# A change to a kernel

A Trainium2 kernel in raw Bass. Each change is traced through the code before it is run; then its result is given, and at the end why.

## The inputs

From the reference program:

~~~python
kernel_name = 'mk_seq_preln_d2_jaxref_r8_9b059a'
~~~

The reference program's inputs, by name, type and shape:

~~~text
L0_attn_x: bfloat16 [1, 2048, 256]
L0_attn_W_qkv: bfloat16 [256, 768]
L0_attn_b_qkv: bfloat16 [768]
L0_attn_W_out: bfloat16 [256, 256]
L0_attn_b_out: bfloat16 [256]
L0_ffn_router_w: float32 [2048, 256]
L0_ffn_router_b: float32 [2048]
L0_ffn_expert_w: float32 [8, 256, 256]
L0_ffn_expert_b: float32 [8, 256]
L1_attn_d_kv_w: float32 [64, 256]
L1_attn_d_kv_b: float32 [64]
L1_attn_u_k_w: float32 [2048, 64]
L1_attn_u_k_b: float32 [2048]
L1_attn_u_v_w: float32 [2048, 64]
L1_attn_u_v_b: float32 [2048]
L1_attn_d_q_w: float32 [64, 256]
L1_attn_d_q_b: float32 [64]
L1_attn_u_q_w: float32 [2048, 64]
L1_attn_u_q_b: float32 [2048]
L1_attn_qr_w: float32 [1024, 64]
L1_attn_qr_b: float32 [1024]
L1_attn_out_w: float32 [256, 2048]
L1_attn_out_b: float32 [256]
L1_ffn_SU_ug: float32 [256]
L1_ffn_SU_dp: float32 [1024]
L1_ffn_Wscale_ug: float32 [2048]
L1_ffn_Wscale_dp: float32 [256]
L1_ffn_W_up: float32 [1024, 256]
L1_ffn_W_gate: float32 [1024, 256]
L1_ffn_W_down: float32 [256, 1024]
~~~

## The kernel

This version passes the check below. Parts that the changes do not touch are left out, as marked.

~~~python
from contextlib import ExitStack
import concourse.bass as bass
from concourse import mybir
F32 = mybir.dt.float32
BF16 = mybir.dt.bfloat16
ACT = mybir.ActivationFunctionType
ALU = mybir.AluOpType
AX_X = mybir.AxisListType.X
P = 128
BANK = 512
EPS = 1e-5
MASKED = -1e30
class Signal:
    def __init__(self, sem):
        self.sem, self.n, self.trip, self.per = sem, 0, None, 0
    def by(self, ins, step=1):
        ins.then_inc(self.sem, step)
        self.n += step
        return self.n
    def lift(self, eng):
        eng.sem_inc(self.sem, 1)
        self.n += 1
    def wait(self, eng, n=None):
        n = self.n if n is None else n
        eng.wait_ge(self.sem, n if self.trip is None else self.trip * self.per + n)
    def enter(self, trip, per):
        self.trip, self.per, self.start = trip, per, self.n
    def leave(self, trips):
        assert self.n - self.start == self.per, (self.n - self.start, self.per)
        self.n, self.trip = self.start + trips * self.per, None
def decoder_two_layers(nc, x_in, wqk, bqk, wv, bv, wout, bout, rwT, rb, ewT, eb,
                       dlatT, blat, uq, uk, bq, uv, buv, qr1T, qr2T, br1, br2, outwT, outb,
                       su_ug, su_dp, ws_ug, ws_dp, wupT, wgateT, wdownT,
                       c_ident, c_mask, c_had, c_cos, c_sin, out):
    T, D = x_in.shape[1], x_in.shape[2]
    NT, KD, NB = T // P, D // P, T // BANK
    NH = wqk.shape[1]
    HD = 16
    E, O = 8, D
    C = 64
    DH = 128
    INTER = wupT.shape[1]
    NI = INTER // P
    pe, dve, act, pool, sp = nc.tensor, nc.vector, nc.scalar, nc.gpsimd, nc.sync
    top = ExitStack()
    def sb(ctx, name, shape, dt=F32):
        return ctx.enter_context(nc.sbuf_tensor(name, shape, dt))
    def signal(name):
        return Signal(top.enter_context(nc.semaphore(name)))
    with top:
        psS = top.enter_context(nc.psum_tensor("psS", [P, 4 * BANK], F32))
        psT = [top.enter_context(nc.psum_tensor(f"psT{i}", [P, BANK], F32)) for i in range(2)]
        psO = top.enter_context(nc.psum_tensor("psO", [P, BANK], F32))
        psP = top.enter_context(nc.psum_tensor("psP", [P, BANK], F32))
        psTb = [t[:, :].bitcast(BF16) for t in psT]
        s_load0, s_load1, s_load2, s_load3 = (signal(f"s_load{i}") for i in range(4))
        s_store = signal("s_store")
        s_dve = signal("s_dve")
        s_actc = signal("s_actc")
        s_pool = signal("s_pool")
# ... lines 61 to 63 left out
        s_mm = signal("s_mm")
        s_ev = signal("s_ev")
        s_eva = signal("s_eva")
        s_sc = signal("s_sc")
        s_nm = signal("s_nm")
        s_exp = signal("s_exp")
        s_tr = signal("s_tr")
        s_te = signal("s_te")
        s_tea = signal("s_tea")
        s_pv = signal("s_pv")
        s_on = signal("s_on")
# ... lines 75 to 80 left out
        for sig in (s_sc, s_tr, s_pv):
            sig.lift(pe)
        for sig in (s_nm, s_on, s_te):
            sig.lift(dve)
        for sig in (s_exp, s_tea):
            sig.lift(act)
        s_pool.lift(pool)
        def link(ins):
            s_dve.by(ins)
            s_dve.wait(dve)
        def load(sig, dst, src, eng=None):
            sig.by((eng or sp).dma_start(dst, src), 16)
        def broadcast(src):
            return src.partition_broadcast(P)
        ident = sb(top, "ident", [P, P])
        identb = sb(top, "identb", [P, P], BF16)
        x1 = sb(top, "x1", [P, NT, D], BF16)
        x2 = sb(top, "x2", [P, NT, D])
# ... lines 99 to 101 left out
        load(s_load0, ident[:, :], c_ident)
        def layernorm(x, h):
            for t in range(NT):
                ins = dve.bn_stats(stats[:, t, :], x[:, t, :])
            link(ins)
            for t in range(NT):
                ins = dve.bn_aggr(mv[:, t, :], stats[:, t, :])
            link(ins)
            s_ln.by(dve.tensor_scalar(rstd[:, :], mv[:, :, 1], EPS, None, ALU.add))
            s_ln.wait(act)
            s_sq.by(act.activation(rstd[:, :], rstd[:, :], ACT.Sqrt))
            s_sq.wait(dve)
            link(dve.reciprocal(rstd[:, :], rstd[:, :]))
            for t in range(NT):
                s_h.by(dve.tensor_scalar(h[:, t, :], x[:, t, :], mv[:, t, 0:1], rstd[:, t:t + 1],
                                         ALU.subtract, ALU.mult))
        def to_features(h, hT, idn, dt):
            per = 4 if dt == F32 else 8
            first = s_h.n - NT
            jobs = [(t, k) for k in range(KD) for t in range(NT)]
            freed = [(s_ev, s_ev.n), (s_eva, s_eva.n)]
            for g in range(len(jobs) // per):
                bank = psT[g % 2][:, :] if dt == F32 else psTb[g % 2]
                freed[g % 2][0].wait(pe, freed[g % 2][1])
                for n, (t, k) in enumerate(jobs[g * per:(g + 1) * per]):
                    s_h.wait(pe, first + t + 1)
                    ins = pe.transpose(bank[:, n * P:(n + 1) * P], h[:, t, k * P:(k + 1) * P], idn)
                s_mm.by(ins)
                t0, k0 = jobs[g * per]
                dst = hT[:, k0, t0 * P:(t0 + per) * P]
                if g % 2:
                    s_mm.wait(act)
                    freed[1] = (s_eva, s_eva.by(act.copy(dst, bank[:, 0:per * P])))
                else:
                    s_mm.wait(dve)
                    freed[0] = (s_ev, s_ev.by(dve.tensor_copy(dst, bank[:, 0:per * P])))
            s_eva.wait(pe)
            s_ev.wait(pe)
        def attend(tiles, per, idn, score, P2, PT, value, width, store):
# ... lines 141 to 160 left out
            def exps(n, banks):
                b = n % 2
                i, keys = tiles[n]
                start = s_exp.n
                s_nm.wait(act)
                if n >= 2:
                    s_tr.wait(act, normed[n - 2][0])
                    s_on.wait(act, normed[n - 2][1])
                else:
                    s_tr.wait(act, self_tr[0])
                for j in range(banks):
                    w = min(BANK, keys - j * BANK)
                    s_exp.by(act.activation(P2[:, b, j * BANK:j * BANK + w], psS[:, j * BANK:j * BANK + w], ACT.Exp,
                                            bias=nmax[:, b:b + 1], scale=1.0, accum_out=den[:, b, j:j + 1]))
                scored[n] = (start, s_exp.n)
            def back(n, middle):
                i, keys = tiles[n]
                b = n % 2
                blocks = keys // P
                groups = [(g, min(per, blocks - g)) for g in range(0, blocks, per)]
                copied = []
                for q, (g0, cnt) in enumerate(groups):
                    s_exp.wait(pe, scored[n][1] if q == 0 else scored[n][0] + 1)
                    bank_free[q % 2][0].wait(pe, bank_free[q % 2][1])
                    bank = psT[q % 2][:, :] if per == 4 else psTb[q % 2]
                    for m in range(cnt):
                        ins = pe.transpose(bank[:, m * P:(m + 1) * P], P2[:, b, (g0 + m) * P:(g0 + m + 1) * P], idn)
                    s_tr.by(ins)
                    dst = PT[:, q, 0:cnt * P]
                    use_act = q in (0, 3) if len(groups) > 1 else True
                    if q == 1:
                        middle()
                    eng = act if use_act else dve
                    s_tr.wait(eng)
                    s_pv.wait(eng, pv_done[0])
                    src = bank[:, 0:cnt * P]
                    if use_act:
                        bank_free[q % 2] = (s_tea, s_tea.by(act.copy(dst, src)))
                    else:
                        bank_free[q % 2] = (s_te, s_te.by(dve.tensor_copy(dst, src)))
                    copied.append(bank_free[q % 2])
                    if q >= 1:
                        sums(n, q - 1, groups, copied)
                if len(groups) == 1:
                    middle()
                sums(n, len(groups) - 1, groups, copied)
                banks = -(-keys // BANK)
                s_exp.wait(dve, scored[n][1])
                link(dve.reduce_sum(rden[:, b:b + 1], den[:, b, 0:banks], AX_X))
                link(dve.reciprocal(rden[:, b:b + 1], rden[:, b:b + 1]))
                s_pv.wait(dve)
                s_on.by(dve.tensor_scalar(store(i), psO[:, b * width:(b + 1) * width], rden[:, b:b + 1], None, ALU.mult))
                normed[n] = (s_tr.n, s_on.n)
                pv_done[0] = s_pv.n
            def sums(n, q, groups, copied):
                g0, cnt = groups[q]
                b = n % 2
                copied[q][0].wait(pe, copied[q][1])
                if q == 0:
                    s_on.wait(pe, on_before[0])
                for m in range(cnt):
                    ins = pe.matmul(psO[:, b * width:(b + 1) * width], PT[:, q, m * P:(m + 1) * P], value(g0 + m),
                                    start=(g0 + m == 0), stop=(g0 + m == groups[-1][0] + groups[-1][1] - 1))
                if q == len(groups) - 1:
                    s_pv.by(ins)
                    on_before[0] = s_on.n + 1
# ... lines 227 to 238 left out
        pmax = sb(top, "pmax", [P, 4])
        nmax = sb(top, "nmax", [P, 2])
        den = sb(top, "den", [P, 2, 4])
        rden = sb(top, "rden", [P, 2])
        with ExitStack() as L:
# ... lines 244 to 259 left out
            PT = sb(L, "PT0", [P, 2, 8 * P], BF16)
# ... lines 261 to 321 left out
                def score(i, j, w):
                    last = (j + 1) * BANK >= (i + 1) * P
                    ins = pe.matmul(psS[:, j * BANK:j * BANK + w], qT[:, i * P:(i + 1) * P],
                                    kT[:, j * BANK:j * BANK + w], start=True, stop=not last)
                    if last:
                        ins = pe.matmul(psS[:, i * P:(i + 1) * P], identb[:, :], maskb[:, :], start=False, stop=True)
                    return ins
# ... lines 329 to 355 left out
        with ExitStack() as L:
            hB = sb(L, "hB", [P, NT, D], BF16)
            hBT = sb(L, "hBT", [P, KD, T], BF16)
            EO = E * O
# ... lines 360 to 373 left out
            def split3(dst, src):
                for s in range(3):
                    link(dve.tensor_copy(dst[s], src))
                    if s < 2:
                        link(dve.tensor_tensor(src, src, dst[s], ALU.subtract))
# ... lines 379 to 389 left out
            def products(bank, t, parts, q, cols):
                for s in range(3):
                    for k in range(KD):
                        pe.matmul(bank, hBT[:, k, t * P:(t + 1) * P], parts[s][:, k, cols],
                                  start=(s == 0 and k == 0), stop=False)
                for s in range(3):
                    ins = pe.matmul(bank, onesb[:, :], b3[s][:, q, cols], start=False, stop=(s == 2))
                return ins
            def logits(t):
                s_lc.wait(pe)
                for j in range(4):
                    s_lg.by(products(psS[:, j * BANK:(j + 1) * BANK], t, rw3, 0, slice(j * BANK, (j + 1) * BANK)))
            def experts(t):
                s_mix.wait(pe)
                for j, bank in enumerate((psT[0], psT[1], psO, psP)):
                    s_ex.by(products(bank[:, :], t, ew3, 1, slice(j * BANK, (j + 1) * BANK)))
            logits(0)
            for t in range(NT):
# ... lines 408 to 425 left out
                s_gap.by(dve.tensor_tensor(gap[:, :], hi4[:, 3, :], lo4[:, 3, :], ALU.subtract))
                s_gap.wait(act)
                act.activation(w12[:, 0, :], gap[:, :], ACT.Sigmoid)
                s_sig.by(act.activation(w12[:, 1, :], gap[:, :], ACT.Sigmoid, scale=-1.0))
# ... lines 430 to 448 left out
        with ExitStack() as L:
            ctx1 = sb(L, "ctx1", [P, NT, NH * C])
            BT = sb(L, "BT", [P, NH // 2, D])
            M = ExitStack()
            latT = sb(M, "latT", [P, T])
            kvtok = sb(M, "kvtok", [P, NT, C])
            blat_s = sb(M, "blat_s", [P, 1])
            with ExitStack() as N:
# ... lines 457 to 459 left out
                outb_s = sb(N, "outb_s", [P, D])
                bout1 = sb(N, "bout1", [P, D])
                hC = sb(N, "hC", [P, NT, D])
                hCT = sb(N, "hCT", [P, KD, T])
# ... lines 464 to 472 left out
                layernorm(x2, hC)
# ... lines 474 to 480 left out
                s_ev.by(dve.tensor_scalar(latT[:, :], psS[:, :], blat_s[:, 0:1], None, ALU.add))
                s_ev.wait(pe)
                for g in range(NT // 4):
                    s_ev.wait(pe)
                    for m in range(4):
                        ins = pe.transpose(psT[0][:, m * P:(m + 1) * P], latT[:, (4 * g + m) * P:(4 * g + m + 1) * P], ident[:, :])
                    s_mm.by(ins)
                    s_mm.wait(dve)
                    s_ev.by(dve.tensor_copy(kvtok[:, 4 * g:4 * g + 4, :],
                                            psT[0][:, :].rearrange("p (m c) -> p m c", c=P)[:, :, C:2 * C]))
                for h in range(NH):
# ... lines 492 to 494 left out
                    s_ev.by(dve.tensor_copy(BT[(h % 2) * C:(h % 2 + 1) * C, h // 2, :], psO[0:C, 0:D]))
# ... lines 496 to 500 left out
                link(dve.tensor_tensor(bout1[:, :], psP[:, 0:D], outb_s[:, :], ALU.add))
                for t in range(NT):
                    ins = dve.tensor_tensor(x2[:, t, :], x2[:, t, :], bout1[:, :], ALU.add)
                link(ins)
                nc.all_engine_barrier()
            uq_a = sb(M, "uq_a", [P, NH, C])
            uk_a = sb(M, "uk_a", [P, NH, C])
            bq_a = sb(M, "bq_a", [P, NH])
            qr1_a = sb(M, "qr1_a", [P, NH, C])
            qr2_a = sb(M, "qr2_a", [P, NH, C])
            br1_a = sb(M, "br1_a", [P, NH])
            br2_a = sb(M, "br2_a", [P, NH])
            cos_s = sb(M, "cos_s", [P, T])
            sin_s = sb(M, "sin_s", [P, T])
            beta = sb(M, "beta", [C, NH])
            uq_h = sb(M, "uq_h", [P, C])
            uk_h = sb(M, "uk_h", [P, C])
            wr1 = sb(M, "wr1", [P, P])
            wr2 = sb(M, "wr2", [P, P])
            fold = sb(M, "fold", [C, C])
            t1 = sb(M, "t1", [P, BANK])
            t2 = sb(M, "t2", [P, BANK])
            qT = sb(M, "qT1", [P, T])
            kT = sb(M, "kT1", [P, T])
            P2 = sb(M, "P21", [P, 2, T])
            PT = sb(M, "PT1", [P, 4, 4 * P])
            load(s_load3, uq_a[:, :, :], uq.rearrange("(h p) n -> p h n", p=P))
            load(s_load3, uk_a[:, :, :], uk.rearrange("(h p) n -> p h n", p=P))
            load(s_load3, bq_a[:, :], bq)
            for half in range(2):
                rows = slice(half * C, (half + 1) * C)
                load(s_load3, qr1_a[rows, :, :], qr1T)
                load(s_load3, qr2_a[rows, :, :], qr2T)
                load(s_load3, br1_a[rows, :], br1)
                load(s_load3, br2_a[rows, :], br2)
            load(s_load3, cos_s[:, :], c_cos)
            load(s_load3, sin_s[:, :], c_sin)
            pool.memset(wr1[:, :], 0.0)
            s_pool.by(pool.memset(wr2[:, :], 0.0))
            s_pool.wait(pool)
            s_load3.wait(pe)
            s_load3.wait(dve)
            s_load3.wait(pool)
            for h in range(NH):
                ins = pe.matmul(psP[0:C, h:h + 1], uk_a[:, h, :], bq_a[:, h:h + 1], start=True, stop=True)
            s_mm.by(ins)
            s_mm.wait(dve)
            dve.tensor_copy(beta[:, :], psP[0:C, 0:NH])
            s_ev.by(dve.tensor_copy(kT[0:C, :], latT[C:2 * C, :]))
            s_ev.wait(dve)
            s_ev.wait(pe)
            SCALE = float(DH + C) ** -0.5
            tiles = [(i, T) for i in range(NT)]
            per_trip = {
                s_sc: NT * NB, s_exp: NT * NB, s_nm: NT, s_pv: NT, s_on: NT, s_dve: 3 * NT,
                s_tr: NT * NB, s_te: NT * NB // 2, s_tea: NT * NB // 2, s_mm: 1 + 3 * NB, s_ev: 1 + 4 * NB, s_pool: 6 + NB,
            }
            with nc.Fori(0, NH) as h:
                for sig, per in per_trip.items():
                    sig.enter(h, per)
                s_mm.wait(pool)
                s_pool.wait(pool)
                one = bass.ds(h, 1)
                flat = lambda a: a.rearrange("p a n -> p (a n)")
                s_pool.by(pool.tensor_copy(uq_h[:, :], flat(uq_a[:, one, :])))
                s_pool.by(pool.tensor_copy(uk_h[:, :], flat(uk_a[:, one, :])))
                for w, src in ((wr1, qr1_a), (wr2, qr2_a)):
                    for half in range(2):
                        rows = slice(half * C, (half + 1) * C)
                        s_pool.wait(pool)
                        s_pool.by(pool.tensor_copy(w[rows, rows], flat(src[rows, one, :])))
                s_pool.wait(pe)
                s_on.wait(pe)
                s_mm.by(pe.matmul(psO[0:C, 0:C], uq_h[:, :], uk_h[:, :], start=True, stop=True))
                s_mm.wait(dve)
                s_ev.by(dve.tensor_copy(fold[:, :], psO[0:C, 0:C]))
                s_ev.wait(pe)
                s_sc.wait(dve)
                folded = s_ev.n
                for j in range(NB):
                    cols = slice(j * BANK, (j + 1) * BANK)
                    s_ev.wait(pe)
                    s_mm.by(pe.matmul(psT[0][:, :], wr1[:, :], latT[:, cols], start=True, stop=True))
                    s_mm.by(pe.matmul(psT[1][:, :], wr2[:, :], latT[:, cols], start=True, stop=True))
                    s_mm.by(pe.matmul(psP[0:C, :], fold[:, :], latT[0:C, cols], start=True, stop=True))
                    s_mm.wait(dve, s_mm.n - 2)
                    s_pool.wait(dve)
                    s_ev.by(dve.scalar_tensor_tensor(out=t1[:, :], in0=psT[0][:, :], scalar=br1_a[:, one],
                                                     in1=cos_s[:, cols], op0=ALU.add, op1=ALU.mult))
                    s_mm.wait(dve, s_mm.n - 1)
                    s_ev.by(dve.scalar_tensor_tensor(out=t2[:, :], in0=psT[1][:, :], scalar=br2_a[:, one],
                                                     in1=sin_s[:, cols], op0=ALU.add, op1=ALU.mult))
                    s_mm.wait(dve)
                    s_ev.by(dve.tensor_scalar(qT[0:C, cols], psP[0:C, :], beta[:, one], SCALE, ALU.add, ALU.mult))
                    s_ev.wait(dve, s_ev.n - 1)
                    s_ev.by(dve.tensor_tensor(qT[C:2 * C, cols], t1[0:C, :], t2[0:C, :], ALU.add))
                    s_ev.wait(pool, s_ev.n - 2)
                    s_pool.wait(pool)
                    if j == 0:
                        s_sc.wait(pool)
                    s_pool.by(pool.tensor_tensor(kT[C:2 * C, cols], t1[C:2 * C, :], t2[C:2 * C, :], ALU.add))
                s_ev.wait(pe)
                s_pool.wait(pe)
                def score(i, j, w):
                    return pe.matmul(psS[:, j * BANK:j * BANK + w], qT[:, i * P:(i + 1) * P],
                                     kT[:, j * BANK:j * BANK + w], start=True, stop=True)
                attend(tiles, 4, ident[:, :], score, P2, PT,
                       lambda m: kvtok[:, m, :], C, lambda i: ctx1[:, i, bass.ds(h * C, C)])
                for sig in per_trip:
                    sig.leave(NH)
            nc.all_engine_barrier()
            M.close()
            with ExitStack() as N:
                cT = sb(N, "cT", [P, NH // 2, P])
                KB = NH // 2
                for t in range(NT):
                    for g in range(KB // 4):
                        s_ev.wait(pe)
                        for m in range(4):
                            ins = pe.transpose(psT[g][:, m * P:(m + 1) * P], ctx1[:, t, (4 * g + m) * P:(4 * g + m + 1) * P], ident[:, :])
                        s_mm.by(ins)
                        s_mm.wait(dve)
                        s_ev.by(dve.tensor_copy(cT[:, 4 * g:4 * g + 4, :], psT[g][:, :].rearrange("p (m c) -> p m c", c=P)))
                    s_ev.wait(pe)
                    for m in range(KB):
                        ins = pe.matmul(psO[:, 0:D], cT[:, m, :], BT[:, m, :], start=(m == 0), stop=(m == KB - 1))
                    s_mm.by(ins)
                    s_mm.wait(dve)
                    s_ev.by(dve.tensor_tensor(x2[:, t, :], x2[:, t, :], psO[:, 0:D], ALU.add))
                s_ev.wait(dve)
                nc.all_engine_barrier()
        with ExitStack() as L:
# ... lines 633 to 656 left out
            s_load4.wait(dve)
            s_load4.wait(act)
            link(dve.tensor_scalar(wsd[:, :], wsd[:, :], float(INTER) ** -0.5, None, ALU.mult))
            def minus(a, b):
                return bin(a & b).count("1") % 2
# ... lines 662 to 716 left out
def kernel(**inputs):
# ... lines 718 to 721 left out
    T, D = a["L0_attn_x"].shape[1:]
    NH, HD, C, DH, E = 16, 16, 64, 128, 8
    lay = {}
# ... lines 725 to 728 left out
    bq, bk = b[0:D].reshape(NH, HD), b[D:2 * D].reshape(NH, HD)
# ... lines 730 to 763 left out
    cos, sin = np.cos(angle), np.sin(angle)
    scale = np.float32((DH + C) ** -0.5)
    cos2, sin2 = np.concatenate([cos, cos]), np.concatenate([-sin, sin])
    lay["cos"] = np.concatenate([cos2 * scale, cos2]).astype(np.float32)
    lay["sin"] = np.concatenate([sin2 * scale, sin2]).astype(np.float32)
    nc = bacc.Bacc("TRN2", target_bir_lowering=False, num_devices=1)
    arrays, args = {}, []
    for name, v in lay.items():
        v = np.ascontiguousarray(v)
        arrays[f"in_{name}"] = v
        args.append(nc.dram_tensor(f"in_{name}", v.shape, mybir.dt.from_np(v.dtype), kind="ExternalInput").ap())
    out = nc.dram_tensor("out_x", (1, T, D), F32, kind="ExternalOutput").ap()
# ... lines 776 to 779 left out
~~~

## The check

Each version is built for the chip and then run in the instruction-level simulator with its race detector on. The run must end, and the outputs must be finite and agree with the reference within bounds. A version can fail by a data race, a semaphore race, a deadlock, NaN or inf, wrong values, a read of memory that it has not written, or a refusal by the build. The simulator fills memory that was never written with NaN and refuses most reads of bytes that still belong to an earlier tile.

## Change 1, to the kernel above

~~~diff
--- before.py
+++ after.py
@@ -3,6 +3,7 @@
 from concourse import mybir
 F32 = mybir.dt.float32
 BF16 = mybir.dt.bfloat16
+F32R = mybir.dt.float32r
 ACT = mybir.ActivationFunctionType
 ALU = mybir.AluOpType
 AX_X = mybir.AxisListType.X
@@ -31,7 +32,7 @@
 def decoder_two_layers(nc, x_in, wqk, bqk, wv, bv, wout, bout, rwT, rb, ewT, eb,
                        dlatT, blat, uq, uk, bq, uv, buv, qr1T, qr2T, br1, br2, outwT, outb,
                        su_ug, su_dp, ws_ug, ws_dp, wupT, wgateT, wdownT,
-                       c_ident, c_mask, c_had, c_cos, c_sin, out):
+                       c_ident, c_mask, c_had, c_trig, out):
     T, D = x_in.shape[1], x_in.shape[2]
     NT, KD, NB = T // P, D // P, T // BANK
     NH = wqk.shape[1]
@@ -94,7 +95,6 @@
             return src.partition_broadcast(P)
         ident = sb(top, "ident", [P, P])
         identb = sb(top, "identb", [P, P], BF16)
-        x1 = sb(top, "x1", [P, NT, D], BF16)
         x2 = sb(top, "x2", [P, NT, D])
         stats = sb(top, "stats", [P, NT, 6])
         mv = sb(top, "mv", [P, NT, 2])
@@ -236,10 +236,12 @@
                     back(n, lambda: exps(n + 1, nb))
                 else:
                     back(n, lambda: None)
+        first_layer = ExitStack()
         pmax = sb(top, "pmax", [P, 4])
         nmax = sb(top, "nmax", [P, 2])
         den = sb(top, "den", [P, 2, 4])
         rden = sb(top, "rden", [P, 2])
+        x1 = sb(first_layer, "x1", [P, NT, D], BF16)
         with ExitStack() as L:
             hA = sb(L, "hA", [P, NT, D], BF16)
             hAT = sb(L, "hAT", [P, KD, T], BF16)
@@ -446,21 +448,32 @@
                 s_mix.by(ins)
             s_mix.wait(dve)
             nc.all_engine_barrier()
+        first_layer.close()
         with ExitStack() as L:
-            ctx1 = sb(L, "ctx1", [P, NT, NH * C])
-            BT = sb(L, "BT", [P, NH // 2, D])
-            M = ExitStack()
-            latT = sb(M, "latT", [P, T])
-            kvtok = sb(M, "kvtok", [P, NT, C])
-            blat_s = sb(M, "blat_s", [P, 1])
+            SLOTS = NH + 1
+            SCALE = float(DH + C) ** -0.5
+            latent, rotary = slice(C, 2 * C), slice(0, C)
+            lat_hi = sb(L, "lat_hi", [P, T], F32R)
+            lat_lo = sb(L, "lat_lo", [P, T], F32R)
+            kv_both = sb(L, "kv_both", [P, NT, 2 * C], F32R)
+            BT = sb(L, "BT", [P, SLOTS, D])
+            fold_hi = sb(L, "fold_hi", [C, SLOTS, C], F32R)
+            fold_lo = sb(L, "fold_lo", [C, SLOTS, C], F32R)
+            beta = sb(L, "beta", [P, SLOTS])
+            qr_hi = [sb(L, f"qr_hi{r}", [P, SLOTS, C], F32R) for r in range(2)]
+            qr_lo = [sb(L, f"qr_lo{r}", [P, SLOTS, C], F32R) for r in range(2)]
+            br = [sb(L, f"br{r}", [P, SLOTS]) for r in range(2)]
+            trig = sb(L, "trig", [P, T])
+            load(s_load3, trig[:, :], c_trig)
+            for r, src in enumerate((br1, br2)):
+                for half in (rotary, latent):
+                    load(s_load3, br[r][half, 0:NH], src)
             with ExitStack() as N:
                 outw_s = sb(N, "outw_s", [P, NH, D])
                 uv_s = sb(N, "uv_s", [P, NH, C])
                 buv_s = sb(N, "buv_s", [P, NH])
                 outb_s = sb(N, "outb_s", [P, D])
-                bout1 = sb(N, "bout1", [P, D])
-                hC = sb(N, "hC", [P, NT, D])
-                hCT = sb(N, "hCT", [P, KD, T])
+                blat_s = sb(N, "blat_s", [P, 1])
                 dlat_s = sb(N, "dlat_s", [P, KD, P])
                 load(s_load2, dlat_s[:, :, :], dlatT.rearrange("(k p) n -> p k n", p=P))
                 load(s_load2, blat_s[:, :], blat)
@@ -470,6 +483,10 @@
                 load(s_load2, outb_s[:, :], broadcast(outb))
                 s_load2.wait(pe)
                 s_load2.wait(dve)
+                hC = sb(N, "hC", [P, NT, D])
+                hCT = sb(N, "hCT", [P, KD, T])
+                latf_s = sb(N, "latf", [P, T])
+                latf = latf_s[:, :]
                 layernorm(x2, hC)
                 to_features(hC, hCT, ident[:, :], F32)
                 for j in range(NB):
@@ -478,157 +495,295 @@
                                         start=(k == 0), stop=(k == KD - 1))
                 s_mm.by(ins)
                 s_mm.wait(dve)
-                s_ev.by(dve.tensor_scalar(latT[:, :], psS[:, :], blat_s[:, 0:1], None, ALU.add))
-                s_ev.wait(pe)
+                link(dve.tensor_scalar(latf, psS[:, :], blat_s[:, 0:1], None, ALU.add))
+                link(dve.tensor_copy(lat_hi[:, :], latf))
+                link(dve.tensor_tensor(lat_lo[:, :], latf, lat_hi[:, :].bitcast(F32), ALU.subtract))
+                s_dve.wait(pe)
                 for g in range(NT // 4):
                     s_ev.wait(pe)
                     for m in range(4):
-                        ins = pe.transpose(psT[0][:, m * P:(m + 1) * P], latT[:, (4 * g + m) * P:(4 * g + m + 1) * P], ident[:, :])
+                        ins = pe.transpose(psT[0][:, m * P:(m + 1) * P], latf[:, (4 * g + m) * P:(4 * g + m + 1) * P], ident[:, :])
                     s_mm.by(ins)
                     s_mm.wait(dve)
-                    s_ev.by(dve.tensor_copy(kvtok[:, 4 * g:4 * g + 4, :],
-                                            psT[0][:, :].rearrange("p (m c) -> p m c", c=P)[:, :, C:2 * C]))
+                    kv = psT[0][:, :].rearrange("p (m c) -> p m c", c=P)[:, :, C:2 * C]
+                    link(dve.tensor_copy(kv_both[:, 4 * g:4 * g + 4, 0:C], kv))
+                    s_ev.by(dve.tensor_tensor(kv_both[:, 4 * g:4 * g + 4, C:2 * C], kv,
+                                              kv_both[:, 4 * g:4 * g + 4, 0:C].bitcast(F32), ALU.subtract))
                 for h in range(NH):
                     s_ev.wait(pe)
                     s_mm.by(pe.matmul(psO[0:C, 0:D], uv_s[:, h, :], outw_s[:, h, :], start=True, stop=True))
                     s_mm.wait(dve)
-                    s_ev.by(dve.tensor_copy(BT[(h % 2) * C:(h % 2 + 1) * C, h // 2, :], psO[0:C, 0:D]))
+                    dve.tensor_copy(BT[0:C, h + 1, :], psO[0:C, 0:D])
+                    s_ev.by(dve.tensor_copy(BT[C:2 * C, h + 1, :], psO[0:C, 0:D]))
+                link(dve.memset(BT[:, 0, :], 0.0))
                 for h in range(NH):
                     ins = pe.matmul(psP[:, 0:D], buv_s[:, h:h + 1].broadcast_to([P, P]), outw_s[:, h, :],
                                     start=(h == 0), stop=(h == NH - 1))
                 s_mm.by(ins)
                 s_mm.wait(dve)
-                link(dve.tensor_tensor(bout1[:, :], psP[:, 0:D], outb_s[:, :], ALU.add))
+                link(dve.tensor_tensor(outb_s[:, :], psP[:, 0:D], outb_s[:, :], ALU.add))
                 for t in range(NT):
-                    ins = dve.tensor_tensor(x2[:, t, :], x2[:, t, :], bout1[:, :], ALU.add)
+                    ins = dve.tensor_tensor(x2[:, t, :], x2[:, t, :], outb_s[:, :], ALU.add)
                 link(ins)
                 nc.all_engine_barrier()
-            uq_a = sb(M, "uq_a", [P, NH, C])
-            uk_a = sb(M, "uk_a", [P, NH, C])
-            bq_a = sb(M, "bq_a", [P, NH])
-            qr1_a = sb(M, "qr1_a", [P, NH, C])
-            qr2_a = sb(M, "qr2_a", [P, NH, C])
-            br1_a = sb(M, "br1_a", [P, NH])
-            br2_a = sb(M, "br2_a", [P, NH])
-            cos_s = sb(M, "cos_s", [P, T])
-            sin_s = sb(M, "sin_s", [P, T])
-            beta = sb(M, "beta", [C, NH])
-            uq_h = sb(M, "uq_h", [P, C])
-            uk_h = sb(M, "uk_h", [P, C])
-            wr1 = sb(M, "wr1", [P, P])
-            wr2 = sb(M, "wr2", [P, P])
-            fold = sb(M, "fold", [C, C])
-            t1 = sb(M, "t1", [P, BANK])
-            t2 = sb(M, "t2", [P, BANK])
-            qT = sb(M, "qT1", [P, T])
-            kT = sb(M, "kT1", [P, T])
-            P2 = sb(M, "P21", [P, 2, T])
-            PT = sb(M, "PT1", [P, 4, 4 * P])
-            load(s_load3, uq_a[:, :, :], uq.rearrange("(h p) n -> p h n", p=P))
-            load(s_load3, uk_a[:, :, :], uk.rearrange("(h p) n -> p h n", p=P))
-            load(s_load3, bq_a[:, :], bq)
-            for half in range(2):
-                rows = slice(half * C, (half + 1) * C)
-                load(s_load3, qr1_a[rows, :, :], qr1T)
-                load(s_load3, qr2_a[rows, :, :], qr2T)
-                load(s_load3, br1_a[rows, :], br1)
-                load(s_load3, br2_a[rows, :], br2)
-            load(s_load3, cos_s[:, :], c_cos)
-            load(s_load3, sin_s[:, :], c_sin)
-            pool.memset(wr1[:, :], 0.0)
-            s_pool.by(pool.memset(wr2[:, :], 0.0))
-            s_pool.wait(pool)
-            s_load3.wait(pe)
-            s_load3.wait(dve)
-            s_load3.wait(pool)
-            for h in range(NH):
-                ins = pe.matmul(psP[0:C, h:h + 1], uk_a[:, h, :], bq_a[:, h:h + 1], start=True, stop=True)
-            s_mm.by(ins)
-            s_mm.wait(dve)
-            dve.tensor_copy(beta[:, :], psP[0:C, 0:NH])
-            s_ev.by(dve.tensor_copy(kT[0:C, :], latT[C:2 * C, :]))
-            s_ev.wait(dve)
-            s_ev.wait(pe)
-            SCALE = float(DH + C) ** -0.5
-            tiles = [(i, T) for i in range(NT)]
-            per_trip = {
-                s_sc: NT * NB, s_exp: NT * NB, s_nm: NT, s_pv: NT, s_on: NT, s_dve: 3 * NT,
-                s_tr: NT * NB, s_te: NT * NB // 2, s_tea: NT * NB // 2, s_mm: 1 + 3 * NB, s_ev: 1 + 4 * NB, s_pool: 6 + NB,
-            }
-            with nc.Fori(0, NH) as h:
-                for sig, per in per_trip.items():
-                    sig.enter(h, per)
-                s_mm.wait(pool)
-                s_pool.wait(pool)
-                one = bass.ds(h, 1)
-                flat = lambda a: a.rearrange("p a n -> p (a n)")
-                s_pool.by(pool.tensor_copy(uq_h[:, :], flat(uq_a[:, one, :])))
-                s_pool.by(pool.tensor_copy(uk_h[:, :], flat(uk_a[:, one, :])))
-                for w, src in ((wr1, qr1_a), (wr2, qr2_a)):
-                    for half in range(2):
-                        rows = slice(half * C, (half + 1) * C)
-                        s_pool.wait(pool)
-                        s_pool.by(pool.tensor_copy(w[rows, rows], flat(src[rows, one, :])))
-                s_pool.wait(pe)
-                s_on.wait(pe)
-                s_mm.by(pe.matmul(psO[0:C, 0:C], uq_h[:, :], uk_h[:, :], start=True, stop=True))
-                s_mm.wait(dve)
-                s_ev.by(dve.tensor_copy(fold[:, :], psO[0:C, 0:C]))
-                s_ev.wait(pe)
-                s_sc.wait(dve)
-                folded = s_ev.n
-                for j in range(NB):
-                    cols = slice(j * BANK, (j + 1) * BANK)
-                    s_ev.wait(pe)
-                    s_mm.by(pe.matmul(psT[0][:, :], wr1[:, :], latT[:, cols], start=True, stop=True))
-                    s_mm.by(pe.matmul(psT[1][:, :], wr2[:, :], latT[:, cols], start=True, stop=True))
-                    s_mm.by(pe.matmul(psP[0:C, :], fold[:, :], latT[0:C, cols], start=True, stop=True))
-                    s_mm.wait(dve, s_mm.n - 2)
-                    s_pool.wait(dve)
-                    s_ev.by(dve.scalar_tensor_tensor(out=t1[:, :], in0=psT[0][:, :], scalar=br1_a[:, one],
-                                                     in1=cos_s[:, cols], op0=ALU.add, op1=ALU.mult))
-                    s_mm.wait(dve, s_mm.n - 1)
-                    s_ev.by(dve.scalar_tensor_tensor(out=t2[:, :], in0=psT[1][:, :], scalar=br2_a[:, one],
-                                                     in1=sin_s[:, cols], op0=ALU.add, op1=ALU.mult))
-                    s_mm.wait(dve)
-                    s_ev.by(dve.tensor_scalar(qT[0:C, cols], psP[0:C, :], beta[:, one], SCALE, ALU.add, ALU.mult))
-                    s_ev.wait(dve, s_ev.n - 1)
-                    s_ev.by(dve.tensor_tensor(qT[C:2 * C, cols], t1[0:C, :], t2[0:C, :], ALU.add))
-                    s_ev.wait(pool, s_ev.n - 2)
-                    s_pool.wait(pool)
-                    if j == 0:
-                        s_sc.wait(pool)
-                    s_pool.by(pool.tensor_tensor(kT[C:2 * C, cols], t1[C:2 * C, :], t2[C:2 * C, :], ALU.add))
-                s_ev.wait(pe)
-                s_pool.wait(pe)
-                def score(i, j, w):
-                    return pe.matmul(psS[:, j * BANK:j * BANK + w], qT[:, i * P:(i + 1) * P],
-                                     kT[:, j * BANK:j * BANK + w], start=True, stop=True)
-                attend(tiles, 4, ident[:, :], score, P2, PT,
-                       lambda m: kvtok[:, m, :], C, lambda i: ctx1[:, i, bass.ds(h * C, C)])
-                for sig in per_trip:
-                    sig.leave(NH)
-            nc.all_engine_barrier()
-            M.close()
+            qk_hi = [sb(L, f"qk_hi{b}", [P, 2, T], F32R) for b in range(2)]
+            qk_lo = [sb(L, f"qk_lo{b}", [P, 2, T], F32R) for b in range(2)]
             with ExitStack() as N:
-                cT = sb(N, "cT", [P, NH // 2, P])
-                KB = NH // 2
-                for t in range(NT):
-                    for g in range(KB // 4):
-                        s_ev.wait(pe)
-                        for m in range(4):
-                            ins = pe.transpose(psT[g][:, m * P:(m + 1) * P], ctx1[:, t, (4 * g + m) * P:(4 * g + m + 1) * P], ident[:, :])
-                        s_mm.by(ins)
-                        s_mm.wait(dve)
-                        s_ev.by(dve.tensor_copy(cT[:, 4 * g:4 * g + 4, :], psT[g][:, :].rearrange("p (m c) -> p m c", c=P)))
-                    s_ev.wait(pe)
-                    for m in range(KB):
-                        ins = pe.matmul(psO[:, 0:D], cT[:, m, :], BT[:, m, :], start=(m == 0), stop=(m == KB - 1))
+                uq_s = sb(N, "uq_s", [P, NH, C])
+                uk_s = sb(N, "uk_s", [P, NH, C])
+                bq_s = sb(N, "bq_s", [P, NH])
+                qr_s = [sb(N, f"qr_s{r}", [P, NH, C]) for r in range(2)]
+                load(s_load3, uq_s[:, :, :], uq.rearrange("(h p) n -> p h n", p=P))
+                load(s_load3, uk_s[:, :, :], uk.rearrange("(h p) n -> p h n", p=P))
+                load(s_load3, bq_s[:, :], bq)
+                for r, src in enumerate((qr1T, qr2T)):
+                    for half in (rotary, latent):
+                        load(s_load3, qr_s[r][half, :, :], src)
+                s_load3.wait(pe)
+                s_load3.wait(dve)
+                for r in range(2):
+                    dve.tensor_scalar(qr_s[r][rotary, :, :], qr_s[r][rotary, :, :], SCALE, None, ALU.mult)
+                    link(dve.tensor_scalar(br[r][rotary, 0:NH], br[r][rotary, 0:NH], SCALE, None, ALU.mult))
+                    link(dve.tensor_copy(qr_hi[r][:, 0:NH, :], qr_s[r][:, :, :]))
+                    link(dve.tensor_tensor(qr_lo[r][:, 0:NH, :], qr_s[r][:, :, :], qr_hi[r][:, 0:NH, :].bitcast(F32), ALU.subtract))
+                for g in range(2):
+                    bank = psT[g]
+                    for m in range(8):
+                        ins = pe.matmul(bank[0:C, m * C:(m + 1) * C], uq_s[:, 8 * g + m, :], uk_s[:, 8 * g + m, :],
+                                        start=True, stop=True)
                     s_mm.by(ins)
                     s_mm.wait(dve)
-                    s_ev.by(dve.tensor_tensor(x2[:, t, :], x2[:, t, :], psO[:, 0:D], ALU.add))
-                s_ev.wait(dve)
+                    heads = slice(8 * g, 8 * g + 8)
+                    src = bank[0:C, :].rearrange("p (h c) -> p h c", c=C)
+                    link(dve.tensor_copy(fold_hi[:, heads, :], src))
+                    link(dve.tensor_tensor(fold_lo[:, heads, :], src, fold_hi[:, heads, :].bitcast(F32), ALU.subtract))
+                for h in range(NH):
+                    ins = pe.matmul(psP[0:C, h:h + 1], uk_s[:, h, :], bq_s[:, h:h + 1], start=True, stop=True)
+                s_mm.by(ins)
+                s_mm.wait(dve)
+                link(dve.memset(beta[:, :], 0.0))
+                link(dve.tensor_copy(beta[latent, 0:NH], psP[0:C, 0:NH]))
+                for row in (beta, *br):
+                    dve.tensor_copy(row[:, NH:SLOTS], row[:, 0:1])
+                for w in (fold_hi, fold_lo, *qr_hi, *qr_lo):
+                    link(dve.tensor_copy(w[:, NH:SLOTS, :], w[:, 0:1, :].bitcast(F32)))
+                for b in range(2):
+                    dve.tensor_copy(qk_hi[b][latent, 1, :], lat_hi[latent, :].bitcast(F32))
+                    link(dve.tensor_copy(qk_lo[b][latent, 1, :], lat_lo[latent, :].bitcast(F32)))
                 nc.all_engine_barrier()
+            wr_hi = [sb(L, f"wr_hi{r}", [P, P], F32R) for r in range(2)]
+            wr_lo = [sb(L, f"wr_lo{r}", [P, P], F32R) for r in range(2)]
+            fh = sb(L, "fh", [C, 2, C], F32R)
+            fl = sb(L, "fl", [C, 2, C], F32R)
+            rot = [sb(L, f"rot{r}", [C, 2, BANK]) for r in range(2)]
+            qlat = sb(L, "qlat", [P, BANK])
+            prob = sb(L, "prob", [P, 2, T])
+            probT = sb(L, "probT", [P, NT, 2 * P], F32R)
+            cT = sb(L, "cT", [P, P])
+            s_wt = signal("s_wt")
+            s_pj = signal("s_pj")
+            s_pd = signal("s_pd")
+            s_qk = signal("s_qk")
+            s_m0 = signal("s_m0")
+            s_hi = signal("s_hi")
+            s_lo = signal("s_lo")
+            s_rd = signal("s_rd")
+            s_ct = signal("s_ct")
+            s_op = signal("s_op")
+            s_ac = signal("s_ac")
+            for w in (*wr_hi, *wr_lo):
+                link(dve.tensor_scalar(w[:, :], ident[:, :], 0.0, None, ALU.mult))
+            s_dve.wait(pool)
+            for sig, eng in ((s_wt, pool), (s_qk, pool), (s_pj, pe), (s_op, pe), (s_pd, dve), (s_m0, dve), (s_hi, act),
+                             (s_lo, dve), (s_rd, dve), (s_ct, dve), (s_ac, dve)):
+                sig.lift(eng)
+            def take_weights(slot):
+                s_pj.wait(pool)
+                s_qk.wait(pool)
+                flat = lambda a: a.rearrange("p a n -> p (a n)")
+                for r in range(2):
+                    for w, src in ((wr_hi[r], qr_hi[r]), (wr_lo[r], qr_lo[r])):
+                        for rows in (rotary, latent):
+                            s_wt.wait(pool)
+                            s_wt.by(pool.tensor_copy(w[rows, rows], flat(src[rows, slot, :])))
+                for w, src in ((fh, fold_hi), (fl, fold_lo)):
+                    s_wt.wait(pool)
+                    s_wt.by(pool.tensor_copy(w[:, :, :], src[:, slot, :].broadcast_to([C, 2, C])))
+            def project(piece, slot, b):
+                j, kind = divmod(piece, 3)
+                cols = slice(j * BANK, (j + 1) * BANK)
+                s_ac.wait(pe)
+                s_pd.wait(pe)
+                s_wt.wait(pe)
+                if kind < 2:
+                    pe.matmul(psP[:, :], wr_lo[kind][:, :], lat_hi[:, cols], start=True, stop=False)
+                    pe.matmul(psP[:, :], wr_hi[kind][:, :], lat_lo[:, cols], start=False, stop=False)
+                    s_pj.by(pe.matmul(psP[:, :], wr_hi[kind][:, :], lat_hi[:, cols], start=False, stop=True))
+                else:
+                    pe.matmul(psP[:, :], fl[:, :, :].rearrange("p a n -> p (a n)"), lat_hi[0:C, cols], start=True, stop=False)
+                    pe.matmul(psP[:, :], fh[:, :, :].rearrange("p a n -> p (a n)"), lat_lo[0:C, cols], start=False, stop=False)
+                    s_pj.by(pe.matmul(psP[:, :], fh[:, :, :].rearrange("p a n -> p (a n)"), lat_hi[0:C, cols], start=False, stop=True))
+                s_pj.wait(dve)
+                s_qk.wait(dve)
+                if kind < 2:
+                    for m, rows in enumerate((rotary, latent)):
+                        ins = dve.scalar_tensor_tensor(out=rot[kind][:, m, :], in0=psP[rows, :], scalar=br[kind][rows, slot],
+                                                       in1=trig[(rotary, latent)[kind], cols], op0=ALU.add, op1=ALU.mult)
+                    s_pd.by(ins)
+                else:
+                    dve.tensor_scalar(qlat[latent, :], psP[latent, :], beta[latent, slot], SCALE, ALU.add, ALU.mult)
+                    s_sc.wait(dve)
+                    s_pd.by(dve.tensor_scalar(qk_hi[b][latent, 0, cols], psP[latent, :], beta[latent, slot], SCALE,
+                                              ALU.add, ALU.mult))
+                if kind == 0:
+                    return
+                s_pd.wait(pool)
+                s_sc.wait(pool)
+                s_qk.wait(pool)
+                if kind == 1:
+                    hi, lo, whole = qk_hi[b][rotary, :, cols], qk_lo[b][rotary, :, cols], rot[0][:, :, :]
+                    s_qk.by(pool.tensor_tensor(hi, whole, rot[1][:, :, :], ALU.add))
+                    s_qk.wait(pool)
+                    s_qk.by(pool.tensor_tensor(whole, whole, rot[1][:, :, :], ALU.add))
+                    s_qk.wait(pool)
+                else:
+                    hi, lo, whole = qk_hi[b][latent, 0, cols], qk_lo[b][latent, 0, cols], qlat[latent, :]
+                s_qk.by(pool.tensor_tensor(lo, whole, hi.bitcast(F32), ALU.subtract))
+            tok = {}
+            def scores(n, j):
+                b, i = (n // NT) % 2, n % NT
+                q, k = slice(i * P, (i + 1) * P), slice(j * BANK, (j + 1) * BANK)
+                bank = psS[:, j * BANK:(j + 1) * BANK]
+                s_exp.wait(pe, tok["exp"][j // 2])
+                if i == 0 and j == 0:
+                    s_qk.wait(pe)
+                pe.matmul(bank, qk_lo[b][:, 0, q], qk_hi[b][:, 1, k], start=True, stop=False)
+                pe.matmul(bank, qk_hi[b][:, 0, q], qk_lo[b][:, 1, k], start=False, stop=False)
+                s_sc.by(pe.matmul(bank, qk_hi[b][:, 0, q], qk_hi[b][:, 1, k], start=False, stop=True))
+            def half_max(n, half):
+                s_sc.wait(dve)
+                s_m0.by(dve.tensor_reduce(pmax[:, half:half + 1], psS[:, half * 2 * BANK:(half + 1) * 2 * BANK], AX_X, ALU.max))
+            def row_max(n):
+                s_m0.wait(dve)
+                s_exp.wait(dve)
+                s_nm.by(dve.tensor_reduce(nmax[:, n % 2:n % 2 + 1], pmax[:, 0:2], AX_X, ALU.max, negate=True))
+            def exponentials(n):
+                p = n % 2
+                s_nm.wait(act)
+                s_tr.wait(act, tok["tr"])
+                s_rd.wait(act, tok["rd"])
+                tok["exp"] = []
+                for half in range(2):
+                    cols = slice(half * 2 * BANK, (half + 1) * 2 * BANK)
+                    tok["exp"].append(s_exp.by(act.activation(prob[:, p, cols], psS[:, cols], ACT.Exp, bias=nmax[:, p:p + 1],
+                                                              scale=1.0, accum_out=den[:, p, half:half + 1])))
+            def turn(n, g):
+                p = n % 2
+                bank = psT[g % 2][:, :]
+                s_exp.wait(pe, tok["exp_now"][g // 2])
+                s_lo.wait(pe, tok["lo"][g % 2])
+                for m in range(4):
+                    ins = pe.transpose(bank[:, m * P:(m + 1) * P], prob[:, p, (4 * g + m) * P:(4 * g + m + 1) * P], ident[:, :])
+                s_tr.by(ins)
+                src = bank.rearrange("p (m q) -> p m q", q=P)
+                hi = probT[:, 4 * g:4 * g + 4, 0:P]
+                s_tr.wait(act)
+                s_pv.wait(act, tok["pv"][g])
+                s_hi.by(act.copy(hi, src))
+                return s_hi.n
+            def low(g, hi_at):
+                s_hi.wait(dve, hi_at)
+                src = psT[g % 2][:, :].rearrange("p (m q) -> p m q", q=P)
+                tok["lo"][g % 2] = s_lo.by(dve.tensor_tensor(probT[:, 4 * g:4 * g + 4, P:2 * P], src,
+                                                             probT[:, 4 * g:4 * g + 4, 0:P].bitcast(F32), ALU.subtract))
+            def context(n, g, lo_at):
+                s_lo.wait(pe, lo_at)
+                if g == 0:
+                    s_ct.wait(pe)
+                for m in range(4 * g, 4 * g + 4):
+                    ins = pe.matmul(psO[:, 0:2 * P], kv_both[:, m, :], probT[:, m, :], start=(m == 0), stop=(m == NT - 1))
+                tok["pv"][g] = s_pv.by(ins)
+            def output(n, slot):
+                i, p = n % NT, n % 2
+                s_ct.wait(pe)
+                s_pd.wait(pe)
+                s_ac.wait(pe)
+                s_op.by(pe.matmul(psP[:, 0:D], cT[:, :], BT[:, slot, :].rearrange("p a n -> p (a n)"), start=True, stop=True))
+                s_op.wait(dve)
+                s_rd.wait(dve)
+                s_ac.by(dve.scalar_tensor_tensor(out=x2[:, i, :], in0=psP[:, 0:D], scalar=rden[:, p:p + 1], in1=x2[:, i, :],
+                                                 op0=ALU.mult, op1=ALU.add))
+            def step(n, this, before, nxt):
+                i = n % NT
+                tok["exp_now"] = tok["exp"]
+                scores(n + 1, 0)
+                scores(n + 1, 1)
+                half_max(n + 1, 0)
+                h0 = turn(n, 0)
+                low(0, h0)
+                l0 = s_lo.n
+                scores(n + 1, 2)
+                h1 = turn(n, 1)
+                scores(n + 1, 3)
+                low(1, h1)
+                l1 = s_lo.n
+                half_max(n + 1, 1)
+                row_max(n + 1)
+                if 1 <= i <= 12:
+                    project(i - 1, nxt, (n // NT + 1) % 2)
+                h2 = turn(n, 2)
+                context(n, 0, l0)
+                low(2, h2)
+                l2 = s_lo.n
+                h3 = turn(n, 3)
+                tr_now = s_tr.n
+                exponentials(n + 1)
+                tok["tr"] = tr_now
+                low(3, h3)
+                l3 = s_lo.n
+                output(n - 1, before if i == 0 else this)
+                context(n, 1, l1)
+                context(n, 2, l2)
+                context(n, 3, l3)
+                p = n % 2
+                s_exp.wait(dve, tok["exp_now"][1])
+                link(dve.reduce_sum(den[:, p, 2:3], den[:, p, 0:2], AX_X))
+                tok["rd"] = s_rd.by(dve.reciprocal(rden[:, p:p + 1], den[:, p, 2:3]))
+                s_pv.wait(dve)
+                s_op.wait(dve)
+                s_ct.by(dve.tensor_reduce(cT[:, :], psO[:, 0:2 * P].rearrange("p (s q) -> p q s", s=2), AX_X, ALU.add))
+                if i == 0:
+                    take_weights(nxt)
+            first = slice(0, 1)
+            take_weights(first)
+            for piece in range(12):
+                project(piece, first, 0)
+            tok.update(exp=[s_exp.n] * 2, tr=s_tr.n, rd=s_rd.n, lo=[s_lo.n] * 2, pv=[s_pv.n] * 4)
+            for j in range(NB):
+                scores(0, j)
+                if j % 2:
+                    half_max(0, j // 2)
+            row_max(0)
+            exponentials(0)
+            tok["tr"] = s_tr.n
+            s_rd.by(dve.memset(rden[:, :], 0.0))
+            s_ct.by(dve.tensor_scalar(cT[:, :], ident[:, :], 0.0, None, ALU.mult))
+            tok["rd"] = s_rd.n
+            signals = (s_sc, s_exp, s_nm, s_pv, s_dve, s_tr, s_wt, s_pj, s_pd, s_qk, s_m0, s_hi, s_lo, s_rd, s_ct, s_op, s_ac)
+            PER_TILE = {s_sc: NB, s_exp: 2, s_nm: 1, s_pv: 4, s_dve: 1, s_tr: 4, s_m0: 2, s_hi: 4, s_lo: 4, s_rd: 1, s_ct: 1,
+                        s_op: 1, s_ac: 1}
+            PER_HEAD = {s_wt: 10, s_pj: 12, s_pd: 12, s_qk: 4 * NB}
+            with nc.Fori(0, NH // 2) as pair:
+                for sig in signals:
+                    sig.enter(pair, 2 * NT * PER_TILE[sig] if sig in PER_TILE else 2 * PER_HEAD[sig])
+                for n in range(2 * NT):
+                    slot = [bass.ds(pair * 2 + n // NT + more, 1) for more in range(2)]
+                    step(n, before=slot[0], this=slot[1], nxt=slot[1])
+                for sig in signals:
+                    sig.leave(NH // 2)
+            output(2 * NT - 1, slice(NH, NH + 1))
+            s_ac.wait(dve)
+            nc.all_engine_barrier()
         with ExitStack() as L:
             hD = sb(L, "hD", [P, NT, D])
             hDT = sb(L, "hDT", [P, KD, T])
@@ -762,10 +917,7 @@
     freq = (1.0 / np.float32(10000.0) ** (np.arange(0, C, 2, dtype=np.float32) / np.float32(C))).astype(np.float32)
     angle = (freq[:, None] * np.arange(T, dtype=np.float32)[None, :]).astype(np.float32)
     cos, sin = np.cos(angle), np.sin(angle)
-    scale = np.float32((DH + C) ** -0.5)
-    cos2, sin2 = np.concatenate([cos, cos]), np.concatenate([-sin, sin])
-    lay["cos"] = np.concatenate([cos2 * scale, cos2]).astype(np.float32)
-    lay["sin"] = np.concatenate([sin2 * scale, sin2]).astype(np.float32)
+    lay["trig"] = np.concatenate([cos, cos, -sin, sin]).astype(np.float32)
     nc = bacc.Bacc("TRN2", target_bir_lowering=False, num_devices=1)
     arrays, args = {}, []
     for name, v in lay.items():
~~~

### Trace

1. Hunks in order.
   - `F32R` is added, and `c_trig` replaces `c_cos` and `c_sin`.
   - `x1` moves to `first_layer`, which is closed after the barrier.
   - New layer-2 constants appear: hi/lo pairs, `BT`, `beta`, `br` and `trig`, with SLOTS=17.
   - `bout1` folds into `outb_s`. `latf` is split into `lat_hi`/`lat_lo`, and `kv_both` holds hi and lo.
   - A staging block fills `qr_*`, `fold_*`, `beta` and the fixed latent rows of slot 1 of `qk_*`.
   - Eleven semaphores are added. The head loop becomes 8 trips of 32 pipelined tiles over `psS`, `psT`, `psO` and `psP`.
   - The separate output projection is removed, and the host builds `trig`.

2. Sizes. psS is four banks, so T=2048, NT=16, NB=4. `EO` fills those four banks with E=8, so D=256 and KD=2.

3. Space, in bytes per partition.
   - Top: x2 16384, plus ident, identb, stats, mv and small rows of about 1450. That is about 17.8k.
   - L constants: lat 16384, kv_both 8192, BT 17408, folds 8704, qr 17408, trig 8192, beta and br 204. That is 76492.
   - qk: 65536.
   - Loop buffers: wr 2048, fh/fl 1024, rot 8192, qlat 2048, prob 16384, probT 16384, cT 512. That is 46592.
   - The total is about 206.4k. The Trainium skill's SBUF page gives about 208 KiB usable, which is 212992. About 6.5k remains. Moving `x1` (8192) out is what makes it fit.

4. Are old bytes reused too soon? `first_layer.close()` and each `N` follow `nc.all_engine_barrier()`, and the new loads are issued after it. `x1` is not named in any later printed line.

5. Trip counts.
   - `take_weights` gives 2·2·2+2 = 10 on s_wt.
   - `project` runs 12 pieces: s_pj 12 and s_pd 12. On s_qk, kind 1 gives 3 and kind 2 gives 1, so 16 = 4·NB.
   - Per tile: s_sc 4, s_exp 2, s_nm 1, s_pv 4, s_tr/s_hi/s_lo 4, s_m0 2, s_dve 1 (one `link`), and s_rd, s_ct, s_op, s_ac 1 each.
   - `leave` asserts hold for every entry in `signals`. `s_ev` and `s_mm` are not used inside.

6. Slots. Trip 0, n=0: `before` is slot 0, where BT is zero, and cT and rden are zero, so `output(-1)` adds zero to x2[:,15]. At n=16 `before` is slot 1, which is head 0 because BT is written at h+1. In trip 7, second half, `nxt` is 16, filled with a copy of slot 0. The final `output(31, slice(16,17))` adds head 15's last tile.

7. Do the carried tokens mean the same in a later trip? At entry `tok["exp"]` is [x+1,x+2] with start x+2. Adding trip·64 names the two halves of the previous trip's last `exponentials`. `lo` and `pv` are the full start counts, stricter than needed, and their increments come from work already queued. `tr` and `rd` likewise name the previous tile.

8. psS. `scores(n+1,j)` waits `tok["exp"][j//2]`, so banks 0–1 are free after the first exponential half. `half_max(n+1,0)` reads banks 0–1 while PE later writes 2–3, which are different banks. `exponentials(n+1)` waits s_nm, which follows both maxima. No two engines meet on one bank.

9. psT and probT. `turn(n,2)` waits low(0); low waits `hi_at`, so the ACT copy and DVE read of one bank are serial. The hi write waits `tok["pv"][g]`, the previous tile's context of that group. The lo write follows through s_hi.

10. psP is shared by `project` and `output`. Both wait s_ac and s_pd on PE before writing, so every earlier DVE reader is finished. psO: `context(n,0)` waits s_ct, the reduce that last read it. cT is rewritten after `s_op.wait(dve)`.

11. Queue order in a middle step, n=5.
    - PE: scores 0,1, turn 0, scores 2, turn 1, scores 3, project(4), turn 2, context 0, turn 3, output(4), contexts 1–3.
    - DVE: max 0, low 0, low 1, max 1, row max, project, low 2, low 3, accumulate, sums, cT.
    - ACT: four copies, with the exponentials last.
    - Each wait points to an earlier item, on another queue or on its own: turn 2 needs low 0, turn 3 needs low 1, and exponentials need row max. No cycle forms.

12. Projection buffers. DVE waits all s_qk before rewriting rot or qlat, and Pool waits s_pd. `scores` of the next head waits s_qk at its first tile, when pieces 0–11 (steps 1–12) are queued. The buffer b being filled was last read a head ago, and s_sc is waited on by both writers. Pool's self-waits order its own reads and writes of these buffers.

13. Values. trig rows 0–63 are cos and 64–127 are [-sin, sin], matching kinds 0 and 1. q rows of qr and br are scaled, while k rows are not. The latent q uses (fold+beta)·SCALE. `kv_both` puts kv hi in rows 0–63 of psO and lo below, and columns are prob hi and lo. The reduce sums the two column halves, and BT repeated on both partition halves adds the rest. The division is by rden in `output`.

14. Operands. Every F32R matmul operand is written as F32R by DVE, ACT or Pool, including the zeroed `wr`, and both sides of each product are F32R. GpSimd touches only SBUF. `tensor_tensor` pairs in SBUF start alike: rot at 0 with qk rotary at 0, qlat at 64 with qk latent at 64.

15. One instruction is suspicious: `scalar=br[kind][rows, slot]`, `in1=trig[(rotary, latent)[kind], cols]`. For kind 0, m=1 the scalar starts at partition 64 and in1 at 0. For kind 1, m=0 it is the reverse. The Trainium skill's VectorE page says the compiler back end refuses a `scalar_tensor_tensor` whose SBUF inputs, pointer scalar included, start at different partitions. The hang condition there needs two SBUF tensor inputs, and in0 is in PSUM, so execution itself is sound: each lane takes its own scalar. Whether the back end's verifier is part of this build is not shown. The kernel is made with `bacc.Bacc("TRN2", target_bir_lowering=False, ...)`, and the check runs a simulator. This stays open.

16. Unwritten bytes. beta is memset whole before its latent rows, and br is loaded on both halves and column 16 copied. `den[:, p, 2:3]` is written before it is read, and rden is memset. BT slot 0 is zeroed. Nothing is read early.

17. Weighing. Semaphores, banks, slots and arithmetic close. The only live risk is a refusal over the start partitions in step 15, with the space margin behind it. The riskiest new access is the `psT` bank read by both ACT and DVE, closed by `s_hi.wait(dve, hi_at)`. The forecast is a pass, with a refusal by the build as the alternative.

Verdict before the run: it passes the check (chance of passing: 64 in 100).

### Result

The version passed the check.

## Why change 1 passed

A near version failed with a data race:

~~~text
RaceCondition: Single-core race (core 0)
WRITE(beta) without proper synchronization with prior op WRITE(beta) which is DVE instruction #2611, but this WRITE is only synchronized with DVE instructions through #2610.
Prior Instruction I-4755 : DVE Memset wait:S[s_mm]>=141 out=[dt.float32@beta_set:[[17, 128], [1, 17]]] mode=Const constant=0 
Current Instruction I-4756 : DVE TensorCopy out=[dt.float32@beta_set+1088:[[17, 64], [1, 16]]] in=[dt.float32@psP_set:[[512, 64], [1, 16]]]  update:S[s_dve]++1
~~~

From that version to this one:

~~~diff
--- before.py
+++ after.py
@@ -562,5 +562,5 @@
                 s_mm.by(ins)
                 s_mm.wait(dve)
-                dve.memset(beta[:, :], 0.0)
+                link(dve.memset(beta[:, :], 0.0))
                 link(dve.tensor_copy(beta[latent, 0:NH], psP[0:C, 0:NH]))
                 for row in (beta, *br):
~~~

The rule, shown by the message: two DVE writes to the same bytes need a wait or an explicit drain between them; queue order alone does not satisfy the race detector. `beta` is now `[P, SLOTS]` with 17 columns, so `beta[latent, 0:NH]` covers only partitions 64–127 and 16 columns. The rest comes from a memset of all of `beta`, which overlaps the copy that follows. In the old kernel one copy wrote the whole `[C, NH]` tensor, and no memset preceded it.

The line that keeps this right is `link(dve.memset(beta[:, :], 0.0))`: `link` increments `s_dve` on the memset and makes DVE wait for that count before the copy. The near version has a bare `dve.memset(beta[:, :], 0.0)`. Its message names that pair: I-4755 Memset on `beta_set`, 128 partitions by 17, then I-4756 TensorCopy at offset 1088, which is 64 times 17. The copy was synchronized only through #2610, one short of the memset, #2611. The memset's own wait on `s_mm` orders it and what follows on DVE after PE, but does not order the copy after the memset.

Whether the two writes would reorder on the chip was not run. The Trainium skill's VectorE page measures a same-engine read of unsynchronized bytes as stale; it does not measure two writes.

The trace in hindsight. Steps 7 to 12 carry the pass: the carried tokens, the `psS`, `psT` and `psP` hand-overs and the queue orders match the code, and the counts in step 5 recount. The gap is step 16: "beta is memset whole before its latent rows" is true, but it settles coverage, not order, and the `link` around that memset was never tested. Step 17 therefore ranks the risks without it.

The result settles the doubt in step 15 for this check: its build took the `scalar_tensor_tensor` with `br` and `trig` at partitions 64 and 0. The Trainium skill's VectorE page says the compiler back end refuses such starts, with NCC_IBIR297; whether that back end ran here is not shown. The space margin in step 3 also held.

To carry over. When a change fills a tensor with a memset and then overwrites part of it on the same DVE queue, check that DVE waits for an increment on the memset or on a later DVE compute instruction, or drains, before the second write.
